# Softmax denominators on the Tensor Engine: PSUM layout of the sums and of the tiles that consume them

A Trainium2 kernel in Tile, reviewed for correctness before it was run.

## The reference

~~~python
import numpy as np
import jax
import jax.numpy as jnp
def _softmax(x, axis=-1):
    return jax.nn.softmax(x, axis=axis)
def _gelu(x):
    return jax.nn.gelu(x, approximate=True)
def _silu(x):
    return jax.nn.silu(x)
def _sigmoid(x):
    return jax.nn.sigmoid(x)
def _layernorm(x, axis=-1, eps=1e-5):
    m = jnp.mean(x, axis=axis, keepdims=True)
    v = jnp.var(x, axis=axis, keepdims=True)
    return (x - m) / jnp.sqrt(v + eps)
def _scatter_add(tgt, idx, src, axis=0):
    return tgt.at[idx].add(src)
def _segment_sum(src, seg, n):
    return jax.ops.segment_sum(src, seg, n)
kernel_name = 'mk_conv_preact_d2_conv_nhwc384_e00607'
def setup_inputs(seed: int = 0):
    np.random.seed(seed)
    _w = jnp.asarray
    def _rec_inputs():
        import jax
        import jax.numpy as jnp
        _gk = jax.random.key(seed)
        x = -0.000357 + 1 * jax.random.normal(jax.random.fold_in(_gk, 1), (16, 56, 56, 384), jnp.float32)
        return x
    x = _rec_inputs()
    def _L0_conv_setup():
        import math
        import jax, jax.numpy as jnp
        import numpy as np
        WINDOW = 7
        N_HEAD = 12
        DIM_HEAD = 32
        DIM = 384
        SHIFT = True
        BATCH, H, W = (16, 56, 56)
        def _create_mask(ws, d, upper_lower, left_right):
            m = np.zeros((ws * ws, ws * ws), dtype=np.float32)
            if upper_lower:
                m[-d * ws:, :-d * ws] = 1
                m[:-d * ws, -d * ws:] = 1
            if left_right:
                m = m.reshape(ws, ws, ws, ws)
                m[:, -d:, :, :-d] = float('-inf')
                m[:, :-d, :, -d:] = float('-inf')
                m = m.reshape(ws * ws, ws * ws)
            return m
        _D = WINDOW // 2
        UL_MASK = jnp.asarray(_create_mask(WINDOW, _D, True, False) > 0)
        LR_MASK = jnp.asarray(_create_mask(WINDOW, _D, False, True) > 0)
        def _pos_index():
            idx = np.stack(np.meshgrid(np.arange(WINDOW), np.arange(WINDOW), indexing='ij'), -1).reshape(-1, 2)
            dist = idx[None, :, :] - idx[:, None, :] + (WINDOW - 1)
            return jnp.asarray(dist[..., 0] * (2 * WINDOW - 1) + dist[..., 1])
        POS = _pos_index()
        key = jax.random.key(seed)
        k1, k2, k3, k4, k5 = jax.random.split(key, 5)
        scale = 1.0 / math.sqrt(DIM)
        return {'x': jax.random.normal(k1, (BATCH, H, W, DIM), dtype=jnp.float32), 'w_qkv': jax.random.normal(k2, (3 * N_HEAD * DIM_HEAD, DIM), dtype=jnp.float32) * scale, 'w_out': jax.random.normal(k3, (DIM, N_HEAD * DIM_HEAD), dtype=jnp.float32) * scale, 'b_out': jax.random.normal(k4, (DIM,), dtype=jnp.float32) * 0.01, 'rel_pos_table': jax.random.normal(k5, ((2 * WINDOW - 1) ** 2, N_HEAD), dtype=jnp.float32) * 0.02}
    _L0_conv_all = _L0_conv_setup()
    _L0_conv_in = {k: v for k, v in _L0_conv_all.items() if k in ('w_qkv', 'w_out', 'b_out', 'rel_pos_table', )}
    del _L0_conv_all
    def _L1_conv_setup():
        import jax, jax.numpy as jnp
        import numpy as np
        from jax import lax
        key = jax.random.key(seed)
        k1, k2 = jax.random.split(key)
        x = jax.random.normal(k1, (16, 112, 112, 384), dtype=jnp.float32)
        w = jax.random.normal(k2, (3, 3, 384, 1), dtype=jnp.float32)
        return {'x': x, 'w': w}
    _L1_conv_all = _L1_conv_setup()
    _L1_conv_in = {k: v for k, v in _L1_conv_all.items() if k in ('w', )}
    del _L1_conv_all
    return {
        "x": x,
        "L0_conv_w_qkv": _L0_conv_in["w_qkv"],
        "L0_conv_w_out": _L0_conv_in["w_out"],
        "L0_conv_b_out": _L0_conv_in["b_out"],
        "L0_conv_rel_pos_table": _L0_conv_in["rel_pos_table"],
        "L1_conv_w": _L1_conv_in["w"],
    }
def reference(x, L0_conv_w_qkv, L0_conv_w_out, L0_conv_b_out, L0_conv_rel_pos_table, L1_conv_w):
    import jax
    import jax.numpy as jnp
    def _L0_conv_ref(x, w_qkv, w_out, b_out, rel_pos_table):
        import math
        import jax, jax.numpy as jnp
        import numpy as np
        WINDOW = 7
        N_HEAD = 12
        DIM_HEAD = 32
        DIM = 384
        SHIFT = True
        BATCH, H, W = (16, 56, 56)
        def _create_mask(ws, d, upper_lower, left_right):
            m = np.zeros((ws * ws, ws * ws), dtype=np.float32)
            if upper_lower:
                m[-d * ws:, :-d * ws] = 1
                m[:-d * ws, -d * ws:] = 1
            if left_right:
                m = m.reshape(ws, ws, ws, ws)
                m[:, -d:, :, :-d] = float('-inf')
                m[:, :-d, :, -d:] = float('-inf')
                m = m.reshape(ws * ws, ws * ws)
            return m
        _D = WINDOW // 2
        UL_MASK = jnp.asarray(_create_mask(WINDOW, _D, True, False) > 0)
        LR_MASK = jnp.asarray(_create_mask(WINDOW, _D, False, True) > 0)
        def _pos_index():
            idx = np.stack(np.meshgrid(np.arange(WINDOW), np.arange(WINDOW), indexing='ij'), -1).reshape(-1, 2)
            dist = idx[None, :, :] - idx[:, None, :] + (WINDOW - 1)
            return jnp.asarray(dist[..., 0] * (2 * WINDOW - 1) + dist[..., 1])
        POS = _pos_index()
        b, height, width, _ = x.shape
        hs, ws = (height // WINDOW, width // WINDOW)
        roll = -(WINDOW // 2)
        if SHIFT:
            x = jnp.roll(x, (roll, roll), axis=(1, 2))
        qkv = x @ w_qkv.T
        q, k, v = jnp.split(qkv, 3, axis=-1)
        def resh(t):
            t = t.reshape(b, hs, WINDOW, ws, WINDOW, N_HEAD, DIM_HEAD)
            return t.transpose(0, 5, 1, 3, 2, 4, 6).reshape(b, N_HEAD, hs * ws, WINDOW * WINDOW, DIM_HEAD)
        q, k, v = (resh(q), resh(k), resh(v))
        score = jnp.einsum('bhwqd,bhwkd->bhwqk', q, k) / math.sqrt(DIM_HEAD)
        rel = rel_pos_table[POS]
        score = score + rel.transpose(2, 0, 1)[None, :, None]
        if SHIFT:
            score = score.at[:, :, -ws:].set(jnp.where(UL_MASK, -jnp.inf, score[:, :, -ws:]))
            score = score.at[:, :, ws - 1::ws].set(jnp.where(LR_MASK, -jnp.inf, score[:, :, ws - 1::ws]))
        attn = jax.nn.softmax(score, axis=-1)
        out = jnp.einsum('bhwqk,bhwkd->bhwqd', attn, v)
        out = out.reshape(b, N_HEAD, hs, ws, WINDOW, WINDOW, DIM_HEAD)
        out = out.transpose(0, 2, 4, 3, 5, 1, 6).reshape(b, height, width, N_HEAD * DIM_HEAD)
        out = out @ w_out.T + b_out
        if SHIFT:
            out = jnp.roll(out, (-roll, -roll), axis=(1, 2))
        return out
    def _L1_conv_ref(x, w):
        import jax, jax.numpy as jnp
        import numpy as np
        from jax import lax
        kh, kw, C, mult = w.shape
        w_clip = jnp.clip(w, -1.0, 1.0)
        binary_kernel = w_clip + lax.stop_gradient(jnp.sign(w_clip) - w_clip)
        k = binary_kernel.reshape(kh, kw, 1, C * mult)
        out = lax.conv_general_dilated(x, k, window_strides=(1, 1), padding='SAME', rhs_dilation=(1, 1), dimension_numbers=('NHWC', 'HWIO', 'NHWC'), feature_group_count=C)
        return out
    def _gn(v, G=32, eps=1e-5):
        B_, H_, W_, C_ = v.shape
        g = v.reshape(B_, H_, W_, G, C_ // G)
        m = jnp.mean(g, axis=(1, 2, 4), keepdims=True)
        s = jnp.var(g, axis=(1, 2, 4), keepdims=True)
        return ((g - m) / jnp.sqrt(s + eps)).reshape(v.shape)
    def _ln_c(v, eps=1e-6):
        m = jnp.mean(v, axis=-1, keepdims=True)
        s = jnp.var(v, axis=-1, keepdims=True)
        return (v - m) / jnp.sqrt(s + eps)
    def _ln_t(v, eps=1e-5):
        m = jnp.mean(v, axis=-1, keepdims=True)
        s = jnp.var(v, axis=-1, keepdims=True)
        return (v - m) / jnp.sqrt(s + eps)
    def _to_tokens(v):
        B_, H_, W_, C_ = v.shape
        return v.reshape(B_, H_ * W_, C_)
    def _from_tokens(t, like):
        return t.reshape(like.shape)
    x = x + _L0_conv_ref(_gn(x), L0_conv_w_qkv, L0_conv_w_out, L0_conv_b_out, L0_conv_rel_pos_table)
    x = x + _L1_conv_ref(_gn(x), L1_conv_w)
    return x
~~~

## The kernel before

This version failed with a data race:

~~~text
PsumBankConflict: PSUM bank conflict (core 0): PE WRITE(ps_1_682) and the earlier PE WRITE(ps_1_682) both use PSUM bank 0, partitions 0-31, and nothing orders them: the earlier instruction is PE instruction #265 and engine PE is only synchronized with PE instructions through #210. PSUM collision: two Tensor Engine matmuls from different row tiles (stationary operands at SBUF partitions 0 and 64, tiling mode 64x32) write the same PSUM bank quadrant (partitions 0-31 and 0-31) without ordering. The PE array runs different row tiles of one tiling mode concurrently; on trn2 this is NRT error 1004 (PSUM_COLLISION) at 4 or more fp32 columns per matmul and silently wrong sums at 1-2 columns. Order the two with a semaphore wait, or put them on different banks. (neuron-cc's scheduler fences such pairs, in a pass concourse does not run; Tile serializes the accesses to each PSUM bank.)
Prior Instruction I-731 :  PE Matmult wait:S[Activation_49]>=44 out=[dt.float32@ps_1_682_set+294:[[2048, 32], [98, 2], [1, 49]]] in=[dt.float32@e0_113_set:[[1536, 49], [1, 98]], dt.float32@ones_100_set:[[128, 49], [1, 32]]] start_tensor_calc=True stop_tensor_calc=True tile_size=(64, 32) tile_position=(0, 0) 
Current Instruction I-732 :  PE Matmult out=[dt.float32@ps_1_682_set+343:[[2048, 32], [98, 2], [1, 49]]] in=[dt.float32@e0_113_set+98304:[[1536, 49], [1, 98]], dt.float32@ones_100_set+8192:[[128, 49], [1, 32]]] start_tensor_calc=True stop_tensor_calc=True tile_size=(64, 32) tile_position=(64, 0) 
~~~

~~~python
import math
from contextlib import ExitStack
import concourse.bass as bass
import concourse.tile as tile
from concourse import mybir
from concourse.masks import make_identity
from concourse._compat import with_exitstack
F32 = mybir.dt.float32
I32 = mybir.dt.int32
AF = mybir.ActivationFunctionType
ALU = mybir.AluOpType
AX = mybir.AxisListType
WIN = 7
SHIFT = WIN // 2
GROUPS = 32
EPS = 1e-5
NEG = -1.0e30
def group_blocks(nch, gsize, P=128):
    n = nch // P
    return [
        (k, m)
        for m in range(n)
        for k in range(n)
        if (k * P) // gsize <= ((m + 1) * P - 1) // gsize and (m * P) // gsize <= ((k + 1) * P - 1) // gsize
    ]
@with_exitstack
def kernel_body(
    ctx: ExitStack,
    tc: tile.TileContext,
    x: bass.AP,
    w_qkv: bass.AP,
    w_out: bass.AP,
    b_out: bass.AP,
    rel_table: bass.AP,
    w_dw: bass.AP,
    gmat: bass.AP,
    wmask: bass.AP,
    out: bass.AP,
):
    nc = tc.nc
    P = 128
    B, H, W, C = x.shape
    NH = rel_table.shape[1]
    D = C // NH
    NC = C // P
    HPC = P // D
    T = WIN * WIN
    NS = H // WIN
    NW = W // WIN
    ST = WIN * W
    UW = 4
    UPS = NW // UW
    NU = NS * UPS
    HT = 64
    BR = 14
    NB = H // BR
    R = W + SHIFT
    LT = 2 * W
    NL = -(-ST // LT)
    QT = HT + T
    OT = 2 * W
    LG = 2
    QSCALE = 1.0 / math.sqrt(D)
    REL = 2 * WIN - 1
    GS = C // GROUPS
    LIMIT = 1600.0
    const = ctx.enter_context(tc.tile_pool(name="const", bufs=1))
    dram = ctx.enter_context(tc.tile_pool(name="dram", bufs=3, space=bass.MemoryType.DRAM))
    xpool = ctx.enter_context(tc.tile_pool(name="x", bufs=11))
    io = ctx.enter_context(tc.tile_pool(name="io", bufs=3))
    two = ctx.enter_context(tc.tile_pool(name="two", bufs=2))
    vpool = ctx.enter_context(tc.tile_pool(name="v", bufs=5))
    ptpool = ctx.enter_context(tc.tile_pool(name="pt", bufs=3))
    bpool = ctx.enter_context(tc.tile_pool(name="xb", bufs=2))
    opool = ctx.enter_context(tc.tile_pool(name="o", bufs=5))
    ypool = ctx.enter_context(tc.tile_pool(name="y", bufs=2))
    small = ctx.enter_context(tc.tile_pool(name="small", bufs=2))
    ps_s = ctx.enter_context(tc.tile_pool(name="ps_s", bufs=1, space=bass.MemoryType.PSUM))
    ps = ctx.enter_context(tc.tile_pool(name="ps", bufs=4, space=bass.MemoryType.PSUM))
    def bank(name):
        return ps.tile([P, 512], F32, tag="mm", name=name)
    ident = const.tile([P, P], F32, tag="ident", name="ident")
    make_identity(nc, ident)
    bo_sb = const.tile([P, NC], F32, tag="bo", name="bo_sb")
    power = const.tile([P, 1], F32, tag="power", name="power")
    ones = const.tile([P, P], F32, tag="ones", name="ones")
    far = const.tile([P, NC, UW * T], F32, tag="far", name="far")
    seen = const.tile([P, B], F32, tag="seen", name="seen")
    again = const.tile([P, 1], I32, tag="again", name="again")
    wq_t = const.tile([P, NC, 3 * C], F32, tag="wq", name="wq_t")
    wo_t = const.tile([P, NC, C], F32, tag="wo", name="wo_t")
    dw_t = const.tile([P, NC, 9], F32, tag="dw", name="dw_t")
    bias = const.tile([P, 2, NH, 2, T], F32, tag="bias", name="bias")
    xn = const.tile([P, NC, NW, HT], F32, tag="xn", name="xn")
    qk = const.tile([P, 2 * NC, ST + HT - T], F32, tag="qk", name="qk")
    vt = const.tile([P, NC, NW, HT], F32, tag="vt", name="vt")
    xls = [const.tile([P, NL, C], F32, tag=f"xl{n}", name=f"xl{n}") for n in range(2)]
    es = [const.tile([P, NH, 2, HT], F32, tag=f"e{n}", name=f"e{n}") for n in range(2)]
    hps = [const.tile([P, BR + 2, W + 2], F32, tag=f"hp{n}", name=f"hp{n}") for n in range(2)]
    spare = [
        *(e.rearrange("q h w k -> q (h w k)").rearrange("q (t c) -> q t c", c=C) for e in es),
        *(a.rearrange("p c w t -> p (c w t)").rearrange("p (t c) -> p t c", c=C) for a in (xn, vt)),
    ]
    def clear():
        for xl in xls:
            nc.gpsimd.memset(xl[:, NL - 1, :], 0.0)
        for t in spare:
            nc.gpsimd.memset(t[:, NL - 1, :], 0.0)
    def clear_more():
        nc.gpsimd.memset(power, -0.5)
        nc.gpsimd.memset(ones, 1.0)
        nc.gpsimd.memset(far, 0.0)
        nc.gpsimd.memset(seen, 0.0)
        for t in (qk[:, :, ST:], *hps):
            nc.gpsimd.memset(t, 0.0)
    def clear_again():
        for t in spare:
            nc.vector.memset(t, 0.0)
    staged = []
    def fetch_weights():
        rows = [w[r * P : (r + 1) * P, :] for w in (w_qkv, w_out) for r in range(w.shape[0] // P)]
        for n in range(0, len(rows), NC):
            wl = xpool.tile([P, NC, ST], F32, tag="x", name=f"wl_{n}")
            for k in range(NC):
                nc.scalar.dma_start(wl[:, k, :C], rows[n + k])
            staged.append(wl)
    def load_weights(n):
        for k in range(NC):
            pw = bank(f"pw_{n}_{k}")
            for c in range(NC):
                nc.tensor.transpose(pw[:, c * P : (c + 1) * P], staged[n][:, k, c * P : (c + 1) * P], ident)
            dst, r = (wq_t, NC * n + k) if n < NC else (wo_t, k)
            copy = nc.scalar.copy if k == 1 else nc.vector.tensor_copy
            copy(dst[:, :, r * P : (r + 1) * P], pw[:, : NC * P].rearrange("p (c q) -> p c q", c=NC))
    def load_depthwise():
        wl = [io.tile([P, LG, C], F32, tag="io", name=f"dwl{n}")[:9, 0, :] for n in range(3)]
        nc.scalar.dma_start(wl[0], w_dw.rearrange("a b c o -> (a b) (c o)"))
        for c in range(NC):
            nc.scalar.dma_start(bo_sb[:, c : c + 1], b_out[c * P : (c + 1) * P].unsqueeze(1))
        nc.vector.tensor_scalar(wl[1], wl[0], -1.0, 1.0, ALU.max, ALU.min)
        nc.vector.tensor_scalar(wl[0], wl[1], 0.0, None, ALU.is_gt)
        nc.vector.tensor_scalar(wl[2], wl[1], 0.0, None, ALU.is_lt)
        nc.vector.tensor_tensor(wl[0], wl[0], wl[2], ALU.subtract)
        nc.vector.tensor_tensor(wl[0], wl[0], wl[1], ALU.subtract)
        nc.vector.tensor_tensor(wl[0], wl[0], wl[1], ALU.add)
        pw = bank("pdw")
        for c in range(NC):
            nc.tensor.transpose(pw[:, c * 9 : (c + 1) * 9], wl[0][:, c * P : (c + 1) * P], ident[:9, :9])
        nc.vector.tensor_copy(dw_t, pw[:, : NC * 9].rearrange("p (c t) -> p c t", c=NC))
    loaded_bias = []
    def load_bias(queue, first_q, last_q, fast):
        if not loaded_bias:
            rel = ypool.tile([P, NC, WIN, R], F32, tag="y", name="rel").rearrange("q c h w -> q (c h w)")[:, : T * NH]
            nc.gpsimd.memset(rel, 0.0)
            loaded_bias.append(rel)
        rel = loaded_bias[0]
        flat = rel.rearrange("q (a n) -> q a n", a=WIN)
        for q in range(first_q, last_q):
            qr, qc = divmod(q, WIN)
            first = qr * REL + qc if fast else (WIN - 1 - qr) * REL + (WIN - 1 - qc)
            row = rel_table[first : first + 1, :]
            src = bass.AP(
                tensor=row.tensor,
                offset=row.offset,
                ap=[[NH, 1], [REL * NH, WIN], [1, WIN * NH]],
            )
            queue.dma_start(flat[q : q + 1], src)
        if last_q < T:
            return
        queue.dma_start(flat[HT : HT + T], flat[0:T])
        mask = ypool.tile([P, NC, WIN, R], F32, tag="y", name="mask").rearrange("q c h w -> q (c h w)")[:, : 2 * T]
        mask = mask.rearrange("q (v k) -> q v k", v=2)
        nc.gpsimd.memset(mask, 0.0)
        for w in range(2):
            queue.dma_start(mask[w * HT : w * HT + T], wmask[0:T, :, 0:T])
        loaded_bias.append(mask)
    def add_bias(fast):
        rel, mask = loaded_bias
        rel_n = rel.rearrange("q (k j i) -> q i j k", j=NC, i=HPC)
        if fast:
            rel_n = rel_n[:, :, :, ::-1]
        loaded_bias.clear()
        for v in range(2):
            for w in range(2):
                for i in range(HPC):
                    nc.vector.tensor_tensor(
                        bias[:, v, i * NC : (i + 1) * NC, w, :],
                        rel_n[:, i],
                        mask[:, v].unsqueeze(1).to_broadcast([P, NC, T]),
                        ALU.add,
                    )
    stats, coefs, parts = {}, {}, {}
    def norm_gather(key, queue):
        st = stats.pop(key)
        name = "%d_%d" % key
        mv = small.tile([P, NC, 2], F32, tag="mv", name=f"mv{name}")
        for c in range(NC):
            nc.vector.bn_aggr(mv[:, c, :], st[:, c].rearrange("p s k -> p (s k)"))
        if key[0]:
            nc.vector.tensor_tensor(mv[:, :, 0], mv[:, :, 0], bo_sb, ALU.add)
        by_channel = dram.tile([C, 2], F32, tag="mvd", name=f"mvd{name}")
        queue.dma_start(by_channel.rearrange("(c p) k -> p c k", p=P), mv)
        gt = small.tile([GROUPS, GS, 2], F32, tag="gt", name=f"gt{name}")
        queue.dma_start(gt.rearrange("g n k -> g (n k)"), by_channel.rearrange("(g n) k -> g (n k)", n=GS))
        parts[key] = gt
    def norm_scale(key, queue, pool=nc.gpsimd):
        gt = parts.pop(key)
        name = "%d_%d" % key
        g = small.tile([GROUPS, 4], F32, tag="g", name=f"g{name}")
        mean, var, rstd, shift = (g[:, n : n + 1] for n in range(4))
        if key[0]:
            var = seen[:GROUPS, key[1] : key[1] + 1]
        dev = small.tile([GROUPS, GS], F32, tag="dev", name=f"dev{name}")
        def fold(x):
            n = GS
            while n > 1:
                half = n // 2
                pool.tensor_tensor(x[:, :half], x[:, :half], x[:, n - half : n], ALU.add)
                n -= half
        pool.tensor_copy(dev, gt[:, :, 0])
        fold(dev)
        pool.tensor_scalar(mean, dev[:, 0:1], 1.0 / GS, None, ALU.mult)
        pool.tensor_tensor(dev, gt[:, :, 0], mean.to_broadcast([GROUPS, GS]), ALU.subtract)
        pool.tensor_tensor(dev, dev, dev, ALU.mult)
        pool.tensor_tensor(dev, dev, gt[:, :, 1], ALU.add)
        fold(dev)
        pool.tensor_scalar(var, dev[:, 0:1], 1.0 / GS, EPS, ALU.mult, ALU.add)
        nc.gpsimd.tensor_tensor(rstd, var, power[:GROUPS], ALU.pow)
        pool.tensor_tensor(shift, mean, rstd, ALU.mult)
        pool.tensor_scalar(shift, shift, -1.0, None, ALU.mult)
        both = small.tile([GROUPS, GS, 2], F32, tag="both", name=f"both{name}")
        pool.tensor_copy(both, g[:, 2:4].unsqueeze(1).to_broadcast([GROUPS, GS, 2]))
        by_channel = dram.tile([C, 2], F32, tag="cod", name=f"cod{name}")
        queue.dma_start(by_channel.rearrange("(g n) k -> g (n k)", n=GS), both.rearrange("g n k -> g (n k)"))
        coef = small.tile([P, NC, 2], F32, tag="coef", name=f"coef{name}", bufs=4)
        queue.dma_start(coef, by_channel.rearrange("(c p) k -> p c k", p=P))
        coefs[key] = coef
    xs = {}
    def staging(s):
        if NS > s >= 2 and s < 2 + len(spare) and staged:
            return spare[s - 2]
        return xls[s % 2]
    def fetch(s):
        b, r = divmod(s, NS)
        xl = staging(s)
        first = r * WIN + SHIFT
        for odd in range(2):
            t, end = 0, (WIN + 1 - odd) // 2
            while t < end:
                row = (first + odd + 2 * t) % H
                n = min(end - t, (H - row + 1) // 2)
                rows = x[b, row : row + 2 * n - 1 : 2].rearrange("t w c -> w t c")
                here = xl[odd * W : (odd + 1) * W, t : t + n, :]
                for lo, hi in ((SHIFT, SHIFT + 48), (SHIFT + 48, W), (W, R)):
                    nc.sync.dma_start(here[lo - SHIFT : hi - SHIFT], rows[lo % W : (hi - 1) % W + 1])
                t += n
    def load(s, c):
        b, r = divmod(s, NS)
        if (0, b) not in stats:
            stats[0, b] = small.tile([P, NC, NS, 6], F32, tag="st0", name=f"st0_{b}", bufs=1)
        if c == 0:
            xs[s] = xpool.tile([P, NC, ST], F32, tag="x", name=f"x_{s}")
        pt = bank(f"pl_{s}_{c}")
        for t in range(NL):
            n = min(LT, max(ST - t * LT, HT + 1))
            nc.tensor.transpose(
                pt[:, t * LT : t * LT + n], staging(s)[:n, t, c * P : (c + 1) * P], ident[:n, :n]
            )
        nc.scalar.copy(
            xs[s][:, c, :].rearrange("p (w r c) -> p r w c", r=WIN, c=WIN),
            pt[:, :ST].rearrange("p (r w c) -> p r w c", w=NW, c=WIN),
        )
        nc.vector.bn_stats(stats[0, b][:, c, r, :], xs[s][:, c, :])
    vs, ots, pts, ys = {}, {}, {}, {}
    raw, shifted, sums, news = {}, {}, {}, []
    def normalize(s):
        coef = coefs[0, s // NS]
        for c in range(NC):
            nc.scalar.activation(
                xn[:, c, :, :T],
                xs[s][:, c, :].rearrange("p (w t) -> p w t", t=T),
                AF.Identity,
                bias=coef[:, c, 1:2],
                scale=coef[:, c, 0:1],
            )
    def query_key(s, m):
        pq = bank(f"pq_{s}_{m}")
        for c in range(NC):
            nc.tensor.matmul(
                pq[:, :ST].rearrange("p (w t) -> p w t", t=T),
                wq_t[:, c, m * P : (m + 1) * P],
                xn[:, c, :, :T],
                start=(c == 0),
                stop=(c == NC - 1),
            )
        nc.scalar.copy(qk[:, m, :ST], pq[:, :ST])
    def value(s, m):
        pv = bank(f"pv_{s}_{m}")
        for c in range(NC):
            nc.tensor.matmul(
                pv[:, :ST].rearrange("p (w t) -> p w t", t=T),
                wq_t[:, c, 2 * C + m * P : 2 * C + (m + 1) * P],
                xn[:, c, :, :T],
                start=(c == 0),
                stop=(c == NC - 1),
            )
        nc.scalar.copy(vt[:, m, :, :T], pv[:, :ST].rearrange("p (w t) -> p w t", t=T))
    def by_key(s, n):
        pk = bank(f"pk_{s}_{n}")
        for m in range(NC):
            nc.tensor.transpose(
                pk[:, m * P : (m + 1) * P], vt[:, m, 2 * n : 2 * n + 2].rearrange("p w t -> p (w t)"), ident
            )
        v = vpool.tile([P, C], F32, tag="v", name=f"v_{s}_{n}")
        nc.scalar.copy(v, pk[:, :C])
        vs[UPS * s + n // 2, n % 2] = v
    def scores(u, fast):
        s, n = divmod(u, UPS)
        pp = ps_s.tile([P, HPC, 512], F32, tag="s", name=f"ps_{u}")
        for j in range(NC):
            for w in range(2):
                for r in range(2):
                    for i in range(HPC):
                        part = slice(i * D, (i + 1) * D)
                        q0 = (n * UW + 2 * r + w) * T
                        row, col = (w, r) if fast else (r, w)
                        k0 = (2 * j + col) * T
                        nc.tensor.matmul(
                            pp[row * HT : (row + 1) * HT, i, k0 : k0 + T],
                            qk[part, NC * fast + j, q0 : q0 + HT],
                            qk[part, NC * (not fast) + j, q0 : q0 + T],
                            start=True,
                            stop=True,
                        )
        raw[u] = pp
    def softmax(u, fast):
        s = u // UPS
        pp = raw[u]
        t = two.tile([P, HPC * NC * 2 * T], F32, tag="t", name=f"t_{u}", bufs=1)
        nc.vector.scalar_tensor_tensor(
            t.rearrange("q (i n) -> q i n", i=HPC),
            pp[:, :, : NC * 2 * T],
            QSCALE,
            bias[:, int(s % NS == NS - 1)].rearrange("q (i j) w k -> q i (j w k)", i=HPC),
            ALU.mult,
            ALU.add,
        )
        shifted[u] = t
        if fast:
            return
        tr = t.rearrange("q (n k) -> q n k", k=T)
        top = small.tile([P, 2 * NH], F32, tag="top", name=f"top_{u}")
        nc.vector.tensor_reduce(top, tr, AX.X, ALU.max)
        nc.vector.tensor_tensor(tr, tr, top.unsqueeze(2).to_broadcast([P, 2 * NH, T]), ALU.subtract)
    def exponential(u, fast):
        t = shifted.pop(u)
        if fast:
            nc.scalar.activation(es[u % 2].rearrange("k h w q -> k (h w q)")[:, : NH * 2 * T], t, AF.Exp)
            return
        e = es[u % 2].rearrange("q h w k -> q (h w) k")[:, :, :T]
        nc.scalar.activation(e, t.rearrange("q (n k) -> q n k", k=T), AF.Exp)
        total = small.tile([P, 2 * NH], F32, tag="total", name=f"total_{u}")
        nc.vector.tensor_reduce(total, e, AX.X, ALU.add)
        inv = small.tile([P, 2 * NH], F32, tag="inv", name=f"inv_{u}")
        nc.vector.reciprocal(inv, total)
        nc.vector.tensor_tensor(e, e, inv.unsqueeze(2).to_broadcast([P, 2 * NH, T]), ALU.mult)
    def transpose(u, j):
        pp = bank(f"pp_{u}_{j}")
        for i in range(HPC):
            nc.tensor.transpose(
                pp[:, i * P : i * P + QT],
                es[u % 2][:QT, i * NC + j].rearrange("q w k -> q (w k)"),
                ident[:QT, :QT],
            )
        pt = ptpool.tile([P, HPC * 2, T], F32, tag="pt", name=f"pt_{u}_{j}")
        nc.scalar.copy(pt, pp.rearrange("k (n q) -> k n q", q=HT)[:, :, :T])
        pts[u, j] = pt
    def by_head(u):
        flat = es[u % 2].rearrange("k h w q -> k (h w q)")[:, : NH * 2 * T]
        return flat.rearrange("k (h r q) -> k h r q", h=NH, r=2)
    def add_up(u, beside):
        e = by_head(u)
        pp = raw[beside]
        su = pp[:, :NC, NC * 2 * T : NC * 2 * T + UW * T]
        for j in range(NC):
            for i in range(HPC):
                for w in range(2):
                    keys = slice(w * HT, w * HT + T)
                    nc.tensor.matmul(
                        su[i * D : (i + 1) * D, j].rearrange("p (r w q) -> p r w q", r=2, w=2)[:, :, w],
                        ones[keys, :D],
                        e[keys, i * NC + j],
                        start=True,
                        stop=True,
                    )
        sums[u] = su
    def attend(u, fast):
        s, n = divmod(u, UPS)
        if n == 0:
            ots[s] = two.tile([P, NC, ST], F32, tag="ot", name=f"ot_{s}")
        po = [bank(f"po_{u}_{w}") for w in range(2)]
        for j in range(NC):
            for r in range(2):
                for i in range(HPC):
                    for w in range(2):
                        h = HPC * j + i
                        keys = slice(w * HT, w * HT + T)
                        nc.tensor.matmul(
                            po[w][i * D : (i + 1) * D, (2 * j + r) * T : (2 * j + r + 1) * T],
                            vs[u, r][keys, h * D : (h + 1) * D],
                            by_head(u)[keys, i * NC + j, r] if fast else pts[u, j][keys, 2 * i + r, :],
                            start=True,
                            stop=True,
                        )
        ot = ots[s][:, :, n * UW * T : (n + 1) * UW * T]
        by_window = ot.rearrange("p j (r w q) -> p j r w q", r=2, w=2)
        for w in range(2):
            nc.scalar.copy(
                by_window[:, :, :, w, :], po[w][:, : NC * 2 * T].rearrange("p (j r q) -> p j r q", j=NC, r=2)
            )
        if not fast:
            return
        su = sums.pop(u)
        ln, inv, left = (
            ptpool.tile([P, NC, UW * T], F32, tag="pt", name=f"{name}_{u}") for name in ("ln", "inv", "left")
        )
        nc.scalar.activation(ln, su, AF.Ln)
        nc.scalar.activation(inv, ln, AF.Exp, scale=-1.0)
        nc.gpsimd.tensor_tensor(ln, ln, ln, ALU.mult)
        nc.gpsimd.tensor_scalar(ln, ln, LIMIT, None, ALU.max)
        nc.gpsimd.tensor_tensor(far, far, ln, ALU.add)
        news.append((su, inv, left, ot))
    def divide():
        su, inv, left, ot = news.pop()
        nc.vector.scalar_tensor_tensor(left, su, -1.0, inv, ALU.mult, ALU.mult)
        nc.vector.scalar_tensor_tensor(left, left, 2.0, inv, ALU.add, ALU.mult)
        nc.vector.tensor_tensor(ot, ot, left, ALU.mult)
    def project(s, m):
        b, r = divmod(s, NS)
        if (1, b) not in stats:
            stats[1, b] = small.tile([P, NC, NS, 6], F32, tag="st1", name=f"st1_{b}", bufs=1)
        if m == 0:
            ys[s] = ypool.tile([P, NC, WIN, R], F32, tag="y", name=f"y_{s}")
        py = bank(f"py_{s}_{m}")
        for c in range(NC):
            nc.tensor.matmul(
                py[:, :ST],
                wo_t[:, c, m * P : (m + 1) * P],
                ots[s][:, c, :],
                start=(c == 0),
                stop=(c == NC - 1),
            )
        view = ys[s][:, m, :, SHIFT:R]
        nc.vector.tensor_tensor(
            view.rearrange("p r (w c) -> p w r c", c=WIN),
            py[:, :ST].rearrange("p (w r c) -> p w r c", r=WIN, c=WIN),
            xs[s][:, m, :].rearrange("p (w r c) -> p w r c", r=WIN, c=WIN),
            ALU.add,
        )
        nc.vector.bn_stats(stats[1, b][:, m, r, :], view)
        if m == NC - 1:
            if b not in mids:
                mids[b] = dram.tile([P, NC, H, R], F32, tag="mid", name=f"mid_{b}")
            del xs[s]
            yt = ys.pop(s)
            nc.gpsimd.tensor_copy(yt[:, :, :, 0:SHIFT], yt[:, :, :, W:R])
            r0 = r * WIN + SHIFT
            n = min(WIN, H - r0)
            nc.gpsimd.dma_start(mids[b][:, :, r0 : r0 + n, :], yt[:, :, 0:n, :])
            if n < WIN:
                nc.gpsimd.dma_start(mids[b][:, :, 0 : WIN - n, :], yt[:, :, n:WIN, :])
    mids, bands, outs, centers = {}, {}, {}, {}
    def center(b):
        coef = coefs[1, b]
        pool = nc.gpsimd
        cen = small.tile([P, NC, 2], F32, tag="cen", name=f"cen_{b}")
        pool.tensor_tensor(cen[:, :, 0], coef[:, :, 0], bo_sb, ALU.mult)
        pool.tensor_tensor(coef[:, :, 1], coef[:, :, 1], cen[:, :, 0], ALU.add)
        pool.tensor_tensor(cen, coef, dw_t[:, :, 4].unsqueeze(2).to_broadcast([P, NC, 2]), ALU.mult)
        pool.tensor_scalar(cen[:, :, 0], cen[:, :, 0], 1.0, None, ALU.add)
        pool.tensor_tensor(cen[:, :, 1], cen[:, :, 1], bo_sb, ALU.add)
        centers[b] = cen
    def band(b, k, c):
        lo, hi = max(k * BR - 1, 0), min((k + 1) * BR + 1, H)
        at = lo - (k * BR - 1)
        xb = bpool.tile([P, BR + 2, R], F32, tag="xb", name=f"xb_{b}_{k}_{c}")
        rows = xb[:, at : at + hi - lo, :]
        nc.sync.dma_start(rows, mids[b][:, c, lo:hi, :])
        bands[b, k, c] = (xb, rows, at, hi - lo)
    count, padded = [0], {}
    def pad(b, k, c):
        coef, cen = coefs[1, b], centers[b]
        xb, rows, at, n = bands.pop((b, k, c))
        hp = hps[count[0] % 2]
        count[0] += 1
        if k == 0:
            nc.gpsimd.memset(hp[:, 0, :], 0.0)
        if k == NB - 1:
            nc.gpsimd.memset(hp[:, BR + 1, :], 0.0)
        nc.scalar.activation(
            hp[:, at : at + n, 1 : W + 1],
            rows[:, :, 0:W],
            AF.Identity,
            bias=coef[:, c, 1:2],
            scale=coef[:, c, 0:1],
        )
        padded[b, k, c] = (hp, xb)
    def middle(b, k, c):
        hp, xb = padded[b, k, c]
        acc = opool.tile([P, BR, W], F32, tag="o", name=f"o_{b}_{k}_{c}")
        nc.scalar.activation(
            acc,
            xb[:, 1 : BR + 1, 0:W],
            AF.Identity,
            bias=centers[b][:, c, 1:2],
            scale=centers[b][:, c, 0:1],
        )
        outs[b, k, c] = acc
    def tap(b, k, c, t):
        dy, dx = divmod(t, 3)
        acc = outs[b, k, c]
        hp, _ = padded[b, k, c]
        nc.vector.scalar_tensor_tensor(
            acc, hp[:, dy : dy + BR, dx : dx + W], dw_t[:, c, t : t + 1], acc, ALU.mult, ALU.add
        )
    def store(b, k, g):
        todo = range(g * LG, min((g + 1) * LG, BR * W // OT))
        flat = [outs[b, k, c].rearrange("p h w -> p (h w)") for c in range(NC)]
        xo = io.tile([P, LG, C], F32, tag="io", name=f"xo_{b}_{k}_{g}")
        for n, t in enumerate(todo):
            po = bank(f"px_{b}_{k}_{t}")
            for c in range(NC):
                nc.tensor.transpose(po[:OT, c * P : (c + 1) * P], flat[c][:, t * OT : (t + 1) * OT], ident)
            nc.scalar.copy(xo[:OT, n, :], po[:OT, :C])
        n = len(todo)
        first = k * BR * W + g * LG * OT
        rows = out[b].rearrange("h w c -> (h w) c")[first : first + n * OT, :]
        nc.sync.dma_start(rows.rearrange("(t p) c -> p t c", p=OT), xo[:OT, :n])
    side = {}
    def at(when, f, *args):
        side.setdefault(int(when), []).append((when, f, args))
    def plan_conv(p, first, step, lead, late, queue):
        at(first, norm_gather, (1, p), queue)
        at(first + 0.1, norm_scale, (1, p), queue)
        at(first + 0.2, center, p)
        first += lead
        for n in range(NB * NC):
            k, c = divmod(n, NC)
            when = first + step * n
            at(when - 1.3 * step, band, p, k, c)
            at(when - 0.65 * step, pad, p, k, c)
            at(when - 0.45 * step, middle, p, k, c)
            for i, t in enumerate((0, 1, 2, 3, 5, 6, 7, 8)):
                at(when + step * i / 8, tap, p, k, c, t)
            if c == NC - 1:
                tiles = -(-BR * W // OT // LG)
                for g in range(tiles):
                    at(when + step + late + 0.3 * g, store, p, k, g)
    def plan_load(b):
        for r in range(NS):
            when = NU * (b - 1) + max(1.3 + 1.2 * r, 2 * r - 3.9)
            if r < 2:
                at(max(NU * (b - 1) - 3 + 1.5 * r, 0.1 * r), fetch, b * NS + r)
            for c in range(NC):
                at(when + 0.9 * c / NC, load, b * NS + r, c)
            if r + 2 < NS:
                at(when + 0.7, fetch, b * NS + r + 2)
        at(when + 0.8, norm_gather, (0, b), nc.gpsimd)
        at(when + 0.9, norm_scale, (0, b), nc.gpsimd)
    def heavy(u):
        s, half = divmod(u, UPS)
        todo = [[] for _ in range(2 * NC)]
        if half == 0:
            if s + 1 < B * NS:
                for m in range(2 * NC):
                    todo[m].append((query_key, (s + 1, m)))
            for n in range(2):
                todo[2 * n + 1].append((by_key, (s, 2 + n)))
        else:
            if s + 1 < B * NS:
                for m in range(NC):
                    todo[m].append((value, (s + 1, m)))
            for m in range(NC):
                todo[NC + m].append((project, (s, m)))
            if s + 1 < B * NS:
                for n in range(2):
                    todo[NC + n].append((by_key, (s + 1, n)))
            if s + 2 < B * NS:
                todo[NC + 1].append((normalize, (s + 2,)))
        return todo
    def run(todo):
        for f, args in todo:
            f(*args)
    def plan(last_queue):
        for b in range(1, B):
            plan_load(b)
            plan_conv(b - 1, NU * b, 1.3 if b < B - 1 else 1.1, 3, 0.6, nc.gpsimd)
    def all_units(fast):
        for m in range(2 * NC):
            query_key(0, m)
        scores(0, fast)
        softmax(0, fast)
        for m in range(NC):
            value(0, m)
        normalize(1)
        exponential(0, fast)
        for n in range(2):
            by_key(0, n)
        plan(nc.sync)
        for u in range(B * NU):
            todo = heavy(u)
            light = [(w, f, a) for w, f, a in sorted(side.pop(u, []), key=lambda i: i[0])]
            more = u + 1 < B * NU
            if more:
                scores(u + 1, fast)
            else:
                raw[u + 1] = ps_s.tile([P, HPC, 512], F32, tag="s", name=f"ps_{u + 1}")
            if fast:
                add_up(u, u + 1)
            else:
                for j in range(NC):
                    transpose(u, j)
            attend(u, fast)
            if more:
                softmax(u + 1, fast)
            if fast:
                divide()
            for i in range(len(todo)):
                run(todo[i])
                if i == NC - 1 and more:
                    exponential(u + 1, fast)
                while light and light[0][0] - u <= (i + 1) / len(todo):
                    _, g, a = light.pop(0)
                    g(*a)
            for _, g, a in light:
                g(*a)
        plan_conv(B - 1, B * NU, 1.0, 1.3, 0.1, nc.sync)
        for _, g, a in sorted((i for u in side for i in side[u]), key=lambda i: i[0]):
            g(*a)
        side.clear()
    with tc.manual_schedule():
        nc.scalar.preload_act_table_set("natural_log_exp_and_others")
        clear()
        staged.append(None)
        for s in range(2 + len(spare)):
            fetch(s)
        staged.clear()
        fetch_weights()
        clear_more()
        load_bias(nc.gpsimd, 0, 38, True)
        for s in range(NS):
            for c in range(NC):
                load(s, c)
            if s + 2 + len(spare) < NS:
                fetch(s + 2 + len(spare))
            if s % 2 and s > 1:
                load_weights(s // 2 - 1)
        norm_gather((0, 0), nc.sync)
        clear_again()
        norm_scale((0, 0), nc.sync, nc.vector)
        load_bias(nc.gpsimd, 38, T, True)
        load_weights(NC)
        load_depthwise()
        add_bias(True)
        normalize(0)
        all_units(True)
        worst = small.tile([P, 2], F32, tag="worst", name="worst")
        nc.vector.tensor_reduce(worst[:, 0:1], far.rearrange("p c n -> p (c n)"), AX.X, ALU.max)
        nc.vector.tensor_scalar(worst[:, 0:1], worst[:, 0:1], LIMIT * B * NU, None, ALU.is_le)
        fine = small.tile([P, B], F32, tag="fine", name="fine")
        nc.vector.tensor_scalar(fine, seen, 1.0e37, None, ALU.is_lt)
        nc.vector.tensor_reduce(worst[:, 1:2], fine, AX.X, ALU.min)
        pf = bank("pf")
        nc.tensor.matmul(pf[:, 0:2], ones, worst, start=True, stop=True)
        both = small.tile([P, 1], F32, tag="both_fine", name="both_fine")
        nc.vector.tensor_reduce(both, pf[:, 0:2], AX.X, ALU.add)
        nc.vector.tensor_scalar(again, both, -1.0, 2.0 * P, ALU.mult, ALU.add)
    redo = nc.values_load(again[0:1, 0:1])
    with tc.If(redo != 0):
        with tc.manual_schedule():
            staged.clear()
            for kept in (xs, stats, coefs, parts, vs, ots, pts, ys, raw, shifted, sums, mids, bands, outs, centers, padded):
                kept.clear()
            clear_again()
            load_bias(nc.gpsimd, 0, T, False)
            add_bias(False)
            for s in range(2):
                fetch(s)
            for s in range(NS):
                for c in range(NC):
                    load(s, c)
                if s + 2 < NS:
                    fetch(s + 2)
            norm_gather((0, 0), nc.sync)
            norm_scale((0, 0), nc.sync, nc.vector)
            normalize(0)
            all_units(False)
_INS = ["x", "L0_conv_w_qkv", "L0_conv_w_out", "L0_conv_b_out", "L0_conv_rel_pos_table", "L1_conv_w"]
def kernel(**inputs):
    import numpy as _np
    import concourse.bacc as _bacc
    import concourse.tile as _tile
    from concourse import mybir as _mybir
    from concourse.bass_utils import run_bass_kernel_spmd as _run
    nc = _bacc.Bacc("TRN2", target_bir_lowering=False, num_devices=1)
    given = {name: _np.ascontiguousarray(inputs[name]) for name in _INS}
    C = given["x"].shape[3]
    gs = C // GROUPS
    ch = _np.arange(128)
    given["gmat"] = _np.stack(
        [
            ((k * 128 + ch[:, None]) // gs == (m * 128 + ch[None, :]) // gs) / _np.float32(gs)
            for k, m in group_blocks(C, gs)
        ],
        axis=1,
    ).astype(_np.float32)
    win, tok = _np.divmod(_np.arange(2 * WIN * WIN), WIN * WIN)
    low = tok >= (WIN - SHIFT) * WIN
    other = win[:, None] != win[None, :]
    given["wmask"] = _np.where(
        _np.stack([other, other | (low[:, None] != low[None, :])], axis=1), _np.float32(NEG), _np.float32(0)
    )
    arrays, args = {}, []
    for name, a in given.items():
        arrays[f"in_{name}_dram"] = a
        args.append(nc.dram_tensor(f"in_{name}_dram", a.shape, _mybir.dt.from_np(a.dtype), kind="ExternalInput").ap())
    shape = given["x"].shape
    args.append(nc.dram_tensor("out_0_dram", shape, F32, kind="ExternalOutput").ap())
    with _tile.TileContext(nc) as tc:
        kernel_body(tc, *args)
    r = _run(nc, [arrays], core_ids=[0])
    return r.results[0]["out_0_dram"]
~~~

## The change

The fast attention path sums the exponentials over keys with a ones-matmul, into the spare columns of the next unit's score tile. The new layout gives each of the four windows of a unit its own PSUM bank, so the two key halves (SBUF partitions 0 and 64) never write the same bank. One matmul now covers the three heads of a partition group for one window, so 16 matmuls replace 24. The log, reciprocal and range-check tiles take the same window-major shape, and the final multiply permutes its view to match the attention output.

~~~diff
--- before.py
+++ after.py
@@ -83,9 +83,9 @@
     make_identity(nc, ident)
     bo_sb = const.tile([P, NC], F32, tag="bo", name="bo_sb")
     power = const.tile([P, 1], F32, tag="power", name="power")
     ones = const.tile([P, P], F32, tag="ones", name="ones")
-    far = const.tile([P, NC, UW * T], F32, tag="far", name="far")
+    far = const.tile([P, UW, NC * T], F32, tag="far", name="far")
     seen = const.tile([P, B], F32, tag="seen", name="seen")
     again = const.tile([P, 1], I32, tag="again", name="again")
     wq_t = const.tile([P, NC, 3 * C], F32, tag="wq", name="wq_t")
     wo_t = const.tile([P, NC, C], F32, tag="wo", name="wo_t")
@@ -379,18 +379,17 @@
         flat = es[u % 2].rearrange("k h w q -> k (h w q)")[:, : NH * 2 * T]
         return flat.rearrange("k (h r q) -> k h r q", h=NH, r=2)
     def add_up(u, beside):
         e = by_head(u)
-        pp = raw[beside]
-        su = pp[:, :NC, NC * 2 * T : NC * 2 * T + UW * T]
-        for j in range(NC):
+        su = raw[beside][:, :, NC * 2 * T : NC * 3 * T]
+        for r in range(2):
             for i in range(HPC):
                 for w in range(2):
                     keys = slice(w * HT, w * HT + T)
                     nc.tensor.matmul(
-                        su[i * D : (i + 1) * D, j].rearrange("p (r w q) -> p r w q", r=2, w=2)[:, :, w],
+                        su[i * D : (i + 1) * D, 2 * r + w].rearrange("p (j q) -> p j q", j=NC),
                         ones[keys, :D],
-                        e[keys, i * NC + j],
+                        e[keys, i * NC : (i + 1) * NC, r],
                         start=True,
                         stop=True,
                     )
         sums[u] = su
@@ -421,9 +420,9 @@
         if not fast:
             return
         su = sums.pop(u)
         ln, inv, left = (
-            ptpool.tile([P, NC, UW * T], F32, tag="pt", name=f"{name}_{u}") for name in ("ln", "inv", "left")
+            ptpool.tile([P, UW, NC * T], F32, tag="pt", name=f"{name}_{u}") for name in ("ln", "inv", "left")
         )
         nc.scalar.activation(ln, su, AF.Ln)
         nc.scalar.activation(inv, ln, AF.Exp, scale=-1.0)
         nc.gpsimd.tensor_tensor(ln, ln, ln, ALU.mult)
@@ -433,9 +432,10 @@
     def divide():
         su, inv, left, ot = news.pop()
         nc.vector.scalar_tensor_tensor(left, su, -1.0, inv, ALU.mult, ALU.mult)
         nc.vector.scalar_tensor_tensor(left, left, 2.0, inv, ALU.add, ALU.mult)
-        nc.vector.tensor_tensor(ot, ot, left, ALU.mult)
+        ot = ot.rearrange("p j (w q) -> p j w q", w=UW)
+        nc.vector.tensor_tensor(ot, ot, left.rearrange("p w (j q) -> p j w q", j=NC), ALU.mult)
     def project(s, m):
         b, r = divmod(s, NS)
         if (1, b) not in stats:
             stats[1, b] = small.tile([P, NC, NS, 6], F32, tag="st1", name=f"st1_{b}", bufs=1)
~~~

## The check

The check is the build for the chip, then a run in the instruction-level simulator with its race detector on. The run must end, and the outputs must be finite and agree with the reference within bounds. The ways it can end:

A. it passes
B. a data race: two accesses to the same memory (SBUF, PSUM or DRAM) that nothing orders, a PSUM bank conflict among them
C. a semaphore race: a wait that different increments can meet, or an increment or clear that is not ordered with a wait and can change what the wait sees
D. deadlock or hang: instructions wait on each other for ever, whether the build finds the cycle, the simulator stops, or the run times out
E. NaN or inf turns up in an output or on the way
F. wrong values: finite, but they differ from the reference by more than the check allows
G. a read of memory that was never written or still holds another tile's data, or an access out of bounds
H. the build refuses the kernel: no space, an operand or instruction that the hardware rules do not allow, or a check of the builder such as low-precision accumulation
I. the chip stops the program with an error

## The review, before the run

**Row tiles and banks in `add_up`.** The reported clash was row tiles 0 and 64 of mode 64x32 in one bank and quadrant. The output is now `su[i * D : (i + 1) * D, 2 * r + w]`. Row tile 0 (w=0) reaches only banks 0 and 2, and row tile 64 (w=1) only banks 1 and 3. This parity holds for every unit, so successive units agree too. `attend` uses the same mode but splits by `po[w]`, in banks of the other pool. `scores` sends row tile i to bank i only.

**Two tiling modes in one bank.** `scores(u + 1)` (mode 32x64) and then `add_up(u, u + 1)` (mode 64x32) write the same banks with no semaphore between them. In bank 1 the score rows are 32-63 and the sum rows 64-127. In bank 2 they are 64-95 and 0-63. The old failure does not prove it, because in bank 0 both started at row 0.

**ScalarE against VectorE on the score tile.** `nc.scalar.activation(ln, su, AF.Ln)` reads all four banks. `softmax(u+1)` reads `pp[:, :, : NC * 2 * T]` in the same banks on VectorE. Read against read is a collision on this chip, and no data dependency orders the pair. It rests on Tile ordering every same-bank pair within one tensor. The order is acyclic: Ln waits for PE, earlier ScalarE work and the earlier users of its `pt` slot, and none of that needs `softmax(u+1)`. This place deserves the least trust. The old layout had the same exposure on three banks, but the run stopped before it could be tested.

**Slot reuse.** `ps_s` has one buffer. `scores(u+2)` must wait for `softmax(u+1)`, Ln(u) and `divide()` of u, all issued in the trip before. The last trip allocates a fresh tile, and only the sum columns of it are written and read. `ln`, `inv` and `left` use three `pt` slots in a fixed order, as before.

**Shapes and coverage.** The sum columns are 294 to 441, which end at byte 1764 and so lie within one 2 KiB bank. Output is [32, 3, 49]; moving is `e[keys, i * NC : (i + 1) * NC, r]`, [49, 3, 49], so N=147. Two r, four i and two w cover four banks and 128 partitions, so Ln reads nothing unwritten. `far` and the `pt` tiles are [128, 4, 147], 588 floats as before, so space is unchanged.

**Indices.** The exponentials are stored as (i, j, r, q), so head slot `i * NC + j` is right. `su[i*32+d, 2r+w, j*49+q]` holds the sum for head 4j+i and window 2r+w. `ot` is (j, r, w, q) on partition i*32+d. `left.rearrange("p w (j q) -> p j w q", j=NC)` matches `ot` viewed as (j, w, q). Three free dimensions on `tensor_tensor` are already used in `project`.

**Accumulation bits.** Every matmul into the score tile has `start=True, stop=True`. Clearing bits leaves the score data intact, and nothing accumulates across groups in that bank.

**Numerics.** `-su*inv`, then `(+2)*inv`, is one Newton step on 1/su. Scores are of order one, so exp without a maximum is safe, and masked keys give zero. Partitions 49-63 and 113-127 are excluded by `keys`. The reference's left-right mask is `-inf > 0`, all false, so leaving it out is correct. `far` adds 1600 over 256 units, 409600 exactly, so `again` is 0 and the redo branch is skipped.

**Other paths.** Key-major bias with the reversed query axis gives `idx[key]-idx[query]+6`, as in the reference. `vt` padding is zeroed by `clear_again`. The `xn`, `qk` and `vt` rewrites follow their last readers in program order. The convolution bands, edge memsets and bias folding check out.

Chances: A 0.79, B 0.11, C 0.01, D 0.02, E 0.01, F 0.03, G 0.01, H 0.02, I 0.00.

Forecast: A

## The result

The version passed the check.

## Why

**Row tiles against banks.** The failing run names the pair. I-731 (row tile 0) and I-732 (row tile 64), both of size (64, 32), wrote bank 0, partitions 0-31. Their offsets, +294 and +343, differ by one window (49), so they are `w` = 0 and 1 at `j` = 0, `i` = 0 of the old `add_up`. I-731 shows a semaphore wait and I-732 shows none; two writes on one engine got no fence.

The new output is `su[i * D : (i + 1) * D, 2 * r + w]`. Row tile 0 (`w` = 0) writes banks 0 and 2; row tile 64 (`w` = 1) writes banks 1 and 3. `ps_s` has one buffer, so the parity is the same in every unit. The change touches only this layout and its consumers, and the conflict is gone. Indexing the bank by `r` alone, or by `j` as before, puts both row tiles back in one bank.

**`scores(u + 1)` against `add_up(u, u + 1)`.** `scores` uses 32-row tiles, with partition group `i` writing bank `i`. In bank 1 its rows are 32-63 and those of the sums 64-112. The two differ in tiling mode, and the tool's message states the conflict for "different row tiles of one tiling mode". The pass agrees with that. It does not show whether a fence stood there or the detector simply does not count such pairs.

**ScalarE and VectorE on the score tile.** `nc.scalar.activation(ln, su, AF.Ln)` and the `pp[:, :, : NC * 2 * T]` read in `softmax(u + 1)` touch the same four banks. The tool says "Tile serializes the accesses to each PSUM bank". The two reads sit on different engines, where order needs a semaphore. No conflict was reported, but the generated waits are not shown.

**Index order of the sums.** The exponentials lie as (i, j, r, q), so `e[keys, i * NC : (i + 1) * NC, r]` is three heads by 49 queries. `rearrange("p (j q) -> p j q", j=NC)` takes them in that order. `ot` is (j, r, w, q), which is (j, 2r+w, q), and `left.rearrange("p w (j q) -> p j w q", j=NC)` has the same order. Writing `2 * w + r` would still separate the row tiles (banks 0, 1 against 2, 3). It would, however, exchange the denominators of windows 1 and 2, giving finite wrong values (not run).

**Room and coverage.** The sums take columns 294 to 440 of 512, 588 bytes that end at byte 1764 of a 2048-byte bank. Two `r`, four `i` and two `w` give 16 matmuls that fill those columns of four banks on 128 partitions, so `Ln` reads no unwritten word. `ln`, `inv`, `left` and `far` stay at 588 floats per partition.

**Bits and reuse.** Every matmul into the score tile is `start=True, stop=True` and nothing accumulates there, so a cleared written-bit costs nothing; the score columns stay readable. `scores(u + 2)` takes the single `ps_s` slot only after `softmax(u + 1)`, `Ln` and `divide` of unit u. All three are issued in the earlier trip and none waits on that later write.

**Not settled.** If no squared log exceeds 1600 and every `seen` is below 1.0e37, `far` reaches 1600 × 256 = 409600 exactly and `again` is 0, so the redo branch should be skipped. No printed value shows it, and that branch counts as not run.

## On a chip

The Trainium skill's PSUM page says that two engines on one bank and quadrant at once collide on the chip, read against read included, so the `Ln` read against the `softmax(u + 1)` read relies on a generated wait that nothing above prints. The two tiling modes that share a bank between `scores` and `add_up` rest on the tool message and that page's measurement both speaking of one tiling mode. The vendor guide quoted on the page bars different row tiles from one bank at the same time without naming a mode, and nothing shown measures that pair on a chip.

## The review in hindsight

The forecast was right. The deciding step was the parity count: "Row tile 0 (w=0) reaches only banks 0 and 2, and row tile 64 (w=1) only banks 1 and 3", together with the note that the parity holds for every unit. It was also careful to say that the old failure proves nothing about mixed tiling modes: in bank 0 the score matmuls and I-731 both started at row 0, and the report on I-732 names I-731, not a score matmul.

Two steps were thin, and the review itself gave the first the least trust. The ScalarE and VectorE pair was rested on Tile ordering every same-bank pair within a tensor. Yet the failure message reports a same-bank, same-tensor pair that got no ordering. The review needed to add that the failing pair was on one engine, while this one crosses engines and so needs a semaphore. Also, "The convolution bands, edge memsets and bias folding check out" names no line. The change does not touch that code, but the failing run stopped at the sums of unit 0, so the pass depended on code which that run had not tested.

## What to carry to other kernels

When small matmuls are packed into row tiles, list for each row tile the PSUM banks and partition quadrants it writes, and keep those sets disjoint between row tiles of one tiling mode, or order the writes with a semaphore. Program order on the Tensor Engine does not separate two row tiles of one tiling mode in one bank and quadrant; the failing run shows it. After moving an output to another bank, follow the new axis order through every consumer, because a bank layout free of conflicts can still pair values with the wrong index.
